# A change to a kernel

A Trainium2 kernel in raw Bass. Each change is traced through the code before it is run; then its result is given, and at the end why.

## The inputs

The reference program's inputs, by name, type and shape:

~~~text
L0_attn_a_x: float32 [2, 1024, 128]
L0_attn_a_Wq: float32 [128, 128]
L0_attn_a_bq: float32 [128]
L0_attn_a_Wk: float32 [128, 128]
L0_attn_a_bk: float32 [128]
L0_attn_a_Wv: float32 [128, 128]
L0_attn_a_bv: float32 [128]
L0_attn_a_Wo: float32 [128, 128]
L0_attn_a_bo: float32 [128]
L0_attn_b_Wq: float32 [128, 128]
L0_attn_b_bq: float32 [128]
L0_attn_b_Wk: float32 [128, 128]
L0_attn_b_bk: float32 [128]
L0_attn_b_Wv: float32 [128, 128]
L0_attn_b_bv: float32 [128]
L0_attn_b_Wo: float32 [128, 128]
L0_attn_b_bo: float32 [128]
L0_ffn_gate_w: float32 [64, 128]
L0_ffn_gate_bias: float32 [64]
L0_ffn_eg_w: float32 [64, 64, 128]
L0_ffn_eu_w: float32 [64, 64, 128]
L0_ffn_ed_w: float32 [64, 128, 64]
L0_ffn_sg_w: float32 [128, 128]
L0_ffn_su_w: float32 [128, 128]
L0_ffn_sd_w: float32 [128, 128]
~~~

## The kernel

This version passes the check below. Parts that the changes do not touch are left out, as marked.

~~~python
from contextlib import ExitStack
import concourse.bass as bass
from concourse import mybir
F32 = mybir.dt.float32
BF16 = mybir.dt.bfloat16
F16 = mybir.dt.float16
I32 = mybir.dt.int32
U32 = mybir.dt.uint32
ACT = mybir.ActivationFunctionType
ALU = mybir.AluOpType
AX = mybir.AxisListType
P = 128
B, S, C = 2, 1024, 128
NT = B * S // P
TB = S // P
H, HD = 16, 8
HG = 4
G = H // HG
NG = B * G
CH = 512
# ... lines 21 to 32 left out
WIN = 32
BAND = P + WIN
# ... lines 35 to 39 left out
def semaphore(nc, env, name):
    env.semaphores.append(nc.alloc_semaphore(name))
    return env.semaphores[-1]
def end_of_layer(nc, env, keep=0):
    nc.clear_and_free_semaphores(env.semaphores[keep:])
    nc.all_engine_barrier()
    env.semaphores = env.semaphores[:keep]
# ... lines 47 to 54 left out
def attend_full(nc, env, tag):
# ... lines 56 to 61 left out
    with ExitStack() as ctx:
        sb = lambda n, s, d: ctx.enter_context(nc.sbuf_tensor(f"{tag}_{n}", s, d))
        ps = lambda n, s, d: ctx.enter_context(nc.psum_tensor(f"{tag}_{n}", s, d))
        sem = lambda n: semaphore(nc, env, f"{tag}_{n}")
# ... lines 66 to 81 left out
        weights = env.weights
        bank = sc
# ... lines 84 to 91 left out
        send = env.sends[0]
        dispatch_semaphores(nc, env, tag + "ds", send)
# ... lines 94 to 121 left out
        def rank_of(n, blk, part):
            of_scalar = lambda e: e[0] == "excess"
            kind = of_scalar(entries(n, blk)[part])
            count = sum(of_scalar(e) == kind for e in entries(n, blk)[:part + 1])
# ... lines 126 to 216 left out
        def _(pe):
            def score(n, k, blk, part):
# ... lines 219 to 226 left out
                mm = pe.matmul(sc_bank(n, i), queries, ks[k][rows, jp, h * CH:(h + 1) * CH],
                               start=True, stop=kind != "excess")
                if kind == "excess":
                    pe.wait_ge(minus_ready, PAIR * n + jp + 1)
                    mm = pe.matmul(sc_bank(n, i), queries, minus[n % 2][jp][rows, :], start=False, stop=True)
                mm.then_inc(sc_done, 1)
            def transposed(n, k, s, jp):
                qh, kc = s // TB, s % TB
                pe.wait_ge(exp_done, n * 2 * STEPS + 2 * s + jp + 1)
                for half in (1, 0):
                    rows = slice(HALF * half, HALF * half + KROWS)
                    mm = pe.matmul(st[jp][:, half, :], ks[k][rows, jp, kc * P:(kc + 1) * P],
                                   qs[k][rows, jp, qh * CH:(qh + 1) * CH], start=True, stop=True)
                    mm.then_inc(st_done, 1)
            def weigh(n, k, s):
# ... lines 242 to 246 left out
                for j in range(HG):
                    mm = pe.matmul(pv[32 * j:32 * j + 32, :], vg[k][:, kc, j, :],
# ... lines 249 to 281 left out
            def stage(r, k, nxt, nxt2):
                n = r * 3 + k
                pe.wait_ge(v_ready, n + 1)
                for s in range(STEPS):
# ... lines 286 to 289 left out
                    blocks = score_blocks(s, k, nxt, nxt2)
# ... lines 291 to 310 left out
        def _(act):
            act.sem_inc(exp_done, FREE)
            def zero_rows(part):
                b, i = part // (ZERO_PARTS // B), part % (ZERO_PARTS // B)
                many = B * BLOCKS // ZERO_PARTS
# ... lines 316 to 435 left out
def attend_banded(nc, env, tag):
# ... lines 437 to 443 left out
    with ExitStack() as ctx:
        sb = lambda n, s, d: ctx.enter_context(nc.sbuf_tensor(f"{tag}_{n}", s, d))
        ps = lambda n, s, d: ctx.enter_context(nc.psum_tensor(f"{tag}_{n}", s, d))
        sem = lambda n: semaphore(nc, env, f"{tag}_{n}")
# ... lines 448 to 456 left out
        bank = [ps(f"side{i}", [P, CH], F32) for i in range(2)]
# ... lines 458 to 465 left out
        send = env.sends[0]
        dispatch_semaphores(nc, env, tag + "ds", send)
# ... lines 468 to 545 left out
        def _(pe):
            def scores(n, k, qt, pr):
                first = 0 if qt else WIN
                rows = slice(HALF * pr, HALF * pr + MAXROW)
                pe.wait_ge(red_done, n * 2 * STEPS + 2 * qt + pr + 1)
                for h in range(2):
                    mm = pe.matmul(sc[pr][:, h * BAND + first:(h + 1) * BAND], qs[k][rows, h, qt * P:(qt + 1) * P],
                                   ks[k][rows, h, qt * P - WIN + first:(qt + 1) * P], start=True, stop=True)
                mm.then_inc(sc_done, 1)
            def weigh(n, k, s):
# ... lines 556 to 559 left out
                for a, b in spans:
                    q0 = s * P + a
                    for j in range(HG):
                        mm = pe.matmul(pv[q0 // CH][32 * j:32 * j + 32, q0 % CH:q0 % CH + b - a], vg[k][:, s, j, :],
                                       prob[(2 * s + j // 2) % 4][:, (j % 2) * BAND + a:(j % 2) * BAND + b],
                                       start=s == 0 or (s == 3 and a > 0), stop=True,
                                       skip_group_check=True)
# ... lines 567 to 584 left out
            second, first = second_batch(), first_batch()
# ... lines 586 to 594 left out
            def stage(r, k, nxt, nxt2):
# ... lines 596 to 602 left out
                for s in range(STEPS):
# ... lines 604 to 610 left out
                    blocks = score_blocks(s, k, nxt, nxt2)
                    for off, kk, qt in blocks:
                        scores(n + off, kk, qt, 0)
                    for h in range(2):
                        for pr in range(2):
                            rows = slice(HALF * pr, HALF * pr + KROWS)
                            mm = pe.matmul(st[pr][:, h * BAND:h * BAND + width], ks[k][rows, h, s * P:(s + 1) * P],
                                           qs[k][rows, h, s * P:s * P + width], start=False, stop=True,
                                           skip_group_check=True)
# ... lines 620 to 633 left out
        def _(act):
# ... lines 635 to 657 left out
            second, first = second_batch(), first_batch()
# ... lines 659 to 685 left out
        def _(dve):
# ... lines 687 to 702 left out
            second, first = second_batch(), first_batch()
            def reduce_tile(n, k, qt, beside=None):
                first = 0 if qt else WIN
# ... lines 706 to 721 left out
            def stage(r, k, nxt, nxt2):
# ... lines 723 to 726 left out
                for s in range(STEPS):
                    blocks = score_blocks(s, k, nxt, nxt2)
# ... lines 729 to 736 left out
def start(nc, env, d):
    env.loaded = [semaphore(nc, env, f"A_loaded{i}") for i in range(3)]
    env.stored = [semaphore(nc, env, f"A_stored{b}") for b in range(B)]
    with ExitStack() as ctx:
        sem = lambda n: semaphore(nc, env, f"start_{n}")
        x_in, x1_in, projections_in, loaded, made, ones_set, keys_set, biased, first_stored = map(sem, (
            "x_in", "x1_in", "projections_in", "loaded", "made", "ones_set", "keys_set", "biased", "first_stored"))
        bank = side_banks(nc, ctx, "start")
        n, v = norm_buffers(nc, ctx, env, "startln"), qkv_buffers(nc, ctx, env, "startqkv")
        second = env.second = norm_buffers(nc, ctx, env, "startln2", (
# ... lines 747 to 827 left out
        def _(pool):
            pool.memset(env.minus_half[:, :], -0.5).then_inc(ones_set, 1)
            for m in (env.ident[:, :], env.ident16[:, :]):
                pool.memset(m, 0.0).then_inc(made, 1)
            pool.wait_ge(made, 2)
            for m in (env.ident, env.ident16):
                pool.affine_select(out=m[:, :], in_=m[:, :], compare_op=ALU.not_equal, fill=1.0, base=0,
                                   pattern=[[-1, P]], channel_multiplier=1).then_inc(made, 1)
            pool.wait_ge(made, 4)
# ... lines 837 to 842 left out
            for m in (mq, mk):
                pool.memset(m[:, :], 0.0).then_inc(made, 1)
            pool.wait_ge(made, 6)
            def keep(m, base, step, multiplier):
                v = m[:, :].rearrange("p (a r) -> p a r", a=2)
                pool.affine_select(out=v, in_=v, compare_op=ALU.is_ge, fill=BARRED, base=base,
                                   pattern=[[0, 2], [step, BAND]], channel_multiplier=multiplier).then_inc(made, 1)
            keep(mq, -1, 1, -1)
            keep(mk, 0, 1, -1)
            pool.wait_ge(made, 8)
            keep(mq, WIN, -1, 1)
            keep(mk, WIN - 1, -1, 1)
            pool.wait_ge(made, 10)
            for m in (env.fresh, env.fresh_groups):
                pool.memset(m[:, :, :], 1.0).then_inc(made, 1)
            pool.wait_ge(made, 12)
            for m in (env.fresh, env.fresh_groups):
                pool.memset(m[:, :, 0:1], 0.0).then_inc(made, 1)
            pool.memset(env.zero[:, :], 0.0).then_inc(made, 1)
            for m in (env.ones, env.before):
# ... lines 863 to 873 stand in the diff
            pool.wait_ge(biased, 1)
def use_projections(env, a):
    env.wqk, env.bqk, env.wv, env.bv = a.wqk, a.bqk, a.wv, a.bv
def use_output(env, a):
    env.wo, env.bo = a.wo, a.bo
def banded_attention(nc, env, tag, held):
    env.stored = [semaphore(nc, env, f"{tag}_stored{b}") for b in range(B)]
    attend_banded(nc, env, tag + "att")
    end_of_layer(nc, env, held)
E, GROUPS, TOPG, TOPK = 64, 8, 4, 6
SHARED = 2
PAIRS = (E + SHARED) // 2
ROWS = SHARED + E
# ... lines 887 to 890 left out
CUT_RING = 3
# ... lines 892 to 894 left out
def splitter(nc, ctx, env, d):
    sb = lambda n, s, t: ctx.enter_context(nc.sbuf_tensor(f"split_{n}", s, t))
    sem = lambda n: semaphore(nc, env, f"split_{n}")
# ... lines 898 to 904 left out
    w.raw_in = [sem(f"raw_in{q}") for q in range(len(PIECES))]
    w.stored = [sem(f"stored{i}") for i in range(CUT_RING)]
    w.topped, w.reduced, w.step, w.scaled, w.high, w.low = map(sem, ("topped", "reduced", "step", "scaled", "high", "low"))
# ... lines 908 to 923 left out
def split_sync(sp, env, w, n):
    for q in pieces_of(n):
        i, j = PIECES[q]
        sp.wait_ge(w.low, q + 1)
        cut, stored = w.cut[q % CUT_RING], w.stored[q % CUT_RING]
# ... lines 929 to 979 left out
def side_banks(nc, ctx, tag):
    return [ctx.enter_context(nc.psum_tensor(f"{tag}_side{i}", [P, CH], F32)) for i in range(3)]
# ... lines 982 to 984 left out
def out_buffers(nc, ctx, env, tag, xb=None):
    sb = lambda n, s: ctx.enter_context(nc.sbuf_tensor(f"{tag}_{n}", s, F32))
# ... lines 987 to 990 left out
    o.ut_done, o.rden_ready, o.att_ready, o.at_done, o.attT_ready, o.out_done, o.xb_ready, o.x_ready = (
        semaphore(nc, env, f"{tag}_{n}") for n in (
# ... lines 993 to 997 left out
def out_tensor(pe, env, o, bank, b):
    def turn(i):
        for h in range(2):
# ... lines 1001 to 1003 left out
            for g in range(G):
                mm = pe.transpose(bank[h][:, g * P:(g + 1) * P], env.u[:, G * b + g, t * P:(t + 1) * P], env.ident[:, :])
            mm.then_inc(o.ut_done, 1)
    def turn_back(i):
# ... lines 1008 to 1010 left out
        for h in range(2):
            mm = pe.transpose(bank[2][:, h * P:(h + 1) * P], o.att[:, h, :], env.ident[:, :])
        mm.then_inc(o.at_done, 1)
    def project(i):
        pe.wait_ge(o.attT_ready, i + 1)
        for h in range(2):
            mm = pe.matmul(bank[2][:, (2 + h) * P:(3 + h) * P], o.attT[:, h, :], env.wo[:, :], start=True, stop=True)
# ... lines 1018 to 1038 left out
def out_vector(dve, env, o, bank, b, copies=False):
# ... lines 1040 to 1051 left out
    def add(i):
# ... lines 1053 to 1076 left out
def out_by_tiles_tensor(pe, env, o, bank, b):
    def turn(t):
        if t:
            pe.wait_ge(o.att_ready, t)
        for g in range(G):
            mm = pe.transpose(bank[0][:, g * P:(g + 1) * P], env.u[:, G * b + g, t * P:(t + 1) * P], env.ident[:, :])
# ... lines 1083 to 1111 left out
def out_by_tiles_vector(dve, env, o, bank, b):
# ... lines 1113 to 1122 left out
    def add(t):
# ... lines 1124 to 1138 left out
def norm_buffers(nc, ctx, env, tag, tiles=None):
    sb = lambda n, s: ctx.enter_context(nc.sbuf_tensor(f"{tag}_{n}", s, F32))
# ... lines 1141 to 1144 left out
    n.step, n.var_ready, n.root_ready, n.xn_ready, n.turned, n.copied = (semaphore(nc, env, f"{tag}_{x}") for x in (
        "step", "var_ready", "root_ready", "xn_ready", "turned", "copied"))
    return n
def norm_of_batch_vector(dve, env, n, b, bank=None):
# ... lines 1149 to 1189 left out
def norm_of_batch_scalar(act, env, n, bank, slots=NORM_SLOTS):
# ... lines 1191 to 1196 left out
def norm_of_batch_tensor(pe, env, n, bank, slots=NORM_SLOTS):
    for _ in range(slots - 2):
        yield
    for c in range(2):
        for t in range(4 * c, 4 * c + 4):
            pe.wait_ge(n.xn_ready, t + 1)
            mm = pe.transpose(bank[c][:, (t % 4) * P:(t % 4 + 1) * P], n.xn[:, t, :], env.ident[:, :])
        mm.then_inc(n.turned, 1)
        yield
def route_buffers(nc, ctx, env, tag, tiles=None):
    sb = lambda n, s, t=F32: ctx.enter_context(nc.sbuf_tensor(f"{tag}_{n}", s, t))
# ... lines 1208 to 1211 left out
    q.lg_done, q.sig_ready, q.step, q.masked_ready, q.inv_ready, q.weighted_ready, q.kept = (
        semaphore(nc, env, f"{tag}_{n}") for n in (
# ... lines 1214 to 1219 left out
        k.gt, k.eq, k.rank, k.keep = marks or (sb(f"{name}_{m}", [P, TB, n], BF16) for m in ("gt", "eq", "rank", "keep"))
        return k
    q.of_groups, q.of_experts = picker("groups", GROUPS), picker("experts", E, marks)
    return q
def route_tensor(pe, env, n, q, bank, slots=ROUTE_SLOTS):
    for c in range(2):
        yield
        pe.wait_ge(n.copied, c + 1 if len(bank) == 3 else 2)
        for t in range(4 * c, 4 * c + 4):
            mm = pe.matmul(bank[-1][:, t * E:(t + 1) * E], n.xnT[:, t * P:(t + 1) * P], env.gate[:, :], start=True, stop=True)
# ... lines 1230 to 1232 left out
def route_scalar(act, env, n, q, bank, b, copies=True, slots=ROUTE_SLOTS):
# ... lines 1234 to 1262 left out
def route_vector(dve, env, n, q, send, lows=None):
    count = [0]
# ... lines 1265 to 1267 left out
    def done(ins):
        goes_on(ins)
        dve.wait_ge(q.step, count[0])
# ... lines 1271 to 1302 left out
    of_groups, of_experts = q.of_groups, q.of_experts
# ... lines 1304 to 1308 left out
    if lows is not None:
# ... lines 1310 to 1314 left out
        for c in range(2):
            cs = slice(lows * S + c * CH, lows * S + (c + 1) * CH)
            dve.wait_ge(env.xh_ready[lows], c + 1)
            dve.tensor_tensor(env.xl[:, cs], n.xnT[:, c * CH:(c + 1) * CH], env.xh[:, cs],
                              ALU.subtract).then_inc(env.xl_ready[lows], 1)
    yield
    dve.wait_ge(q.sig_ready, 1)
    done(dve.scalar_tensor_tensor(q.sc[:, :, :], q.sc[:, :, :], 0.5, env.gate_bias[:, :].rearrange(
        "p (o e) -> p o e", o=1).to_broadcast([P, TB, E]), ALU.mult, ALU.add))
    yield
    done(dve.tensor_reduce(q.gs[:, :, :], q.sc[:, :, :].rearrange("p t (g e) -> p t g e", g=GROUPS), AX.X, ALU.max))
# ... lines 1326 to 1329 left out
    done(dve.tensor_copy(q.gsel[:, :, :], of_groups.keep[:, :, :]))
    yield
    dve.tensor_tensor(square(q.masked), square(q.sc), q.gsel[:, :, :].rearrange(
        "p t (g o) -> p t g o", o=1).to_broadcast([P, TB, GROUPS, GROUPS]), ALU.mult).then_inc(q.masked_ready, 1)
    dve.wait_ge(q.masked_ready, 1)
    yield
    yield from best(of_experts, q.masked)
    done(dve.tensor_reduce(q.total[:, :], of_experts.top8[:, :, 0:TOPK], AX.X, ALU.add))
    done(dve.tensor_scalar(q.total[:, :], q.total[:, :], 1e-8, None, ALU.add))
    done(dve.reciprocal(q.inv[:, :], q.total[:, :]))
    dve.tensor_scalar(q.inv[:, :], q.inv[:, :], env.unscale[:, 4:5], None, ALU.mult).then_inc(q.inv_ready, 1)
    yield
    yield from pick(of_experts, q.masked, E, TOPK, env.fresh, HALVES)
    dve.wait_ge(q.step, count[0])
    dve.sem_inc(q.kept, 1)
    yield
def send_buffers(nc, ctx, tag, row=None):
    sb = lambda n, s, t=F32: ctx.enter_context(nc.sbuf_tensor(f"{tag}_{n}", s, t))
    send = Env()
    send.row = sb("row", [P, TB, 2 * C], F16) if row is None else row
# ... lines 1350 to 1363 stand in the diff
    places = bank[0][:, :].rearrange("p (t e) -> p t e", t=TB)
    pe.wait_ge(q.kept, 1)
    for t in range(TB):
        mm = pe.matmul(bank[1][:, 0:E], env.ones[:, :], keep[:, t, :], start=t == 0, stop=t == TB - 1)
# ... lines 1368 to 1379 stand in the diff
    yield
def dispatch_vector(dve, env, q, send, bank):
    steps = [0]
    def done(ins):
        ins.then_inc(send.step, 1)
        steps[0] += 1
        dve.wait_ge(send.step, steps[0])
# ... lines 1387 to 1402 stand in the diff
        steps[0] += 1
    dve.wait_ge(send.step, steps[0])
    dve.tensor_scalar(send.index[:, :, :], send.top[:, :, :], 1.0, None, ALU.subtract).then_inc(send.index_ready, 1)
    yield
    dve.wait_ge(send.turned, 1)
    done(dve.tensor_scalar(send.row_f[:, :], bank[1][0:1, E:E + P], float(E - 1), 256.0, ALU.min, ALU.mult))
    dve.tensor_copy(send.expert[:, :], send.row_f[:, :]).then_inc(send.expert_ready, 1)
# ... lines 1410 to 1412 left out
    done(dve.tensor_scalar(send.back[:, :, :], send.index[:, :, :], 7, 3, ALU.logical_shift_right, ALU.bitwise_and))
    steps[0] += 1
    dve.wait_ge(send.step, steps[0])
    done(dve.tensor_tensor(send.within[:, :, :], send.within[:, :, :], send.back[:, :, :], ALU.bitwise_or))
    done(dve.tensor_scalar(send.back[:, :, :], send.index[:, :, :], 0x7FFFFE00, None, ALU.bitwise_and))
    dve.tensor_tensor(send.back[:, :, :], send.back[:, :, :], send.within[:, :, :], ALU.bitwise_or).then_inc(send.back_ready, 1)
    dve.wait_ge(send.back_ready, 1)
# ... lines 1420 to 1425 stand in the diff
    if b:
        pool.wait_ge(send.index_ready, 1)
        pool.wait_ge(send.low_ready, 2)
    for t in range(TB):
        for k in range(SLOTS):
            pool.indirect_dma_start(env.slots_in[b], bass.IndirectOffsetOnAxis(
                ap=send.index[:, t, k:k + 1].bitcast(U32), axis=0), send.row[:, t, :], None).then_inc(env.scattered[b], 16)
            yield
def qkv_buffers(nc, ctx, env, tag, tiles=None):
    sb = lambda n, s, t: ctx.enter_context(nc.sbuf_tensor(f"{tag}_{n}", s, t))
    v = Env()
    v.rest, v.part = tiles or (sb("rest", [P, 3, CH], F32), sb("part", [P, 2, 3, S], BF16))
    v.mm_done, v.high_ready, v.rest_ready, v.mid_ready, v.low_ready, v.v_done, v.v_out = (
        semaphore(nc, env, f"{tag}_{x}") for x in (
            "mm_done", "high_ready", "rest_ready", "mid_ready", "low_ready", "v_done", "v_out"))
# ... lines 1441 to 1445 left out
def qkv_tensor(pe, env, n, v, bank):
# ... lines 1447 to 1455 left out
    for c in range(2):
        pe.wait_ge(v.rest_ready, c + 5 - len(bank))
        for t in range(4):
            mm = pe.matmul(bank[c][:, t * P:(t + 1) * P], n.xnT[:, (4 * c + t) * P:(4 * c + t + 1) * P],
# ... lines 1460 to 1480 left out
def store_stacks(sp, env, v, b, which=(0, 1), first_stored=None):
# ... lines 1482 to 1488 left out
def qkv_vector(dve, env, v, bank, b, lows=True):
# ... lines 1490 to 1496 left out
    def low(k):
# ... lines 1498 to 1501 left out
        dve.tensor_tensor(v.part[:, i, LOW[i], c * CH:(c + 1) * CH], v.rest[:, k % 3, :],
                          v.part[:, i, MID[i], c * CH:(c + 1) * CH], ALU.subtract).then_inc(v.low_ready, 1)
    def values(c):
        bias = env.bv[:, :].rearrange("p (a g c) -> p a g c", a=1, g=G).to_broadcast([P, 4, G, HG * HD])
        dve.wait_ge(v.v_done, c + 1)
        dve.tensor_tensor(env.vn[:, G * b:G * b + G, 4 * c:4 * c + 4, :].rearrange("p g a c -> p a g c"),
                          bank[c][:, :].rearrange("p (a g c) -> p a g c", a=4, g=G),
                          bias, ALU.add).then_inc(v.v_out, 1)
# ... lines 1510 to 1526 left out
def qkv_gpsimd(pool, env, v, b):
    for k, (i, c) in enumerate(QK):
        pool.wait_ge(v.rest_ready, k + 1)
        pool.wait_ge(v.mid_ready, k + 1)
        pool.tensor_tensor(v.part[:, i, LOW[i], c * CH:(c + 1) * CH], v.rest[:, k % 3, :],
                           v.part[:, i, MID[i], c * CH:(c + 1) * CH], ALU.subtract).then_inc(v.low_ready, 1)
        yield
# ... lines 1534 to 1540 stand in the diff
        pool.indirect_dma_start(rows[:, k, :], None, env.slots_out[j // TB], bass.IndirectOffsetOnAxis(
            ap=env.sends[j // TB].back[:, j % TB, k:k + 1].bitcast(U32), axis=0)).then_inc(done, 16)
def combine_tile(dve, env, j, rows, step, before, done):
    for k in range(SLOTS):
        if k:
            dve.wait_ge(step, before + k)
        dve.scalar_tensor_tensor(env.x[:, j, :], rows[:, k, :], env.sends[j // TB].weight[:, j % TB, k:k + 1],
                                 env.x[:, j, :], ALU.mult, ALU.add).then_inc(done if k == SLOTS - 1 else step, 1)
def experts(nc, env, tag, last):
    N = B * QUADS
    with ExitStack() as ctx:
        sb = lambda n, s, t: ctx.enter_context(nc.sbuf_tensor(f"{tag}_{n}", s, t))
        ps = lambda n, s, t: ctx.enter_context(nc.psum_tensor(f"{tag}_{n}", s, t))
        sem = lambda n: semaphore(nc, env, f"{tag}_{n}")
        spare = [env.queries[:, i, :, :].rearrange("p j t -> p (j t)") for i in range(3)]
        first, shared_w = sb("first", [P, E * 2 * P], F16), sb("shared", [P, 6, P], F16)
        second = env.u[:, :, :].rearrange("p n t -> p (n t)").bitcast(F16)
# ... lines 1558 to 1561 left out
        turned = [sb(f"turned{i}", [P, CH], F16) for i in range(2)]
        rows_out = [env.vn[:, 2 * i:2 * i + 2, :, :].rearrange("p n t c -> p (n t c)") for i in range(OUT_RING)]
        rows_back = [sb(f"rows_back{i}", [P, SLOTS, C], F32) for i in range(BACK_RING)]
        under = sb("under", [P, E], F32)
        ident_h = sb("ident_h", [P, P], F16)
        shared_sil, shared_hid = spare[1].bitcast(F32)[:, 0:CH], spare[1].bitcast(F32)[:, CH:2 * CH]
        shared_high, shared_low = ([spare[2].bitcast(F16)[:, (2 * w + i) * CH:(2 * w + i + 1) * CH] for i in range(2)] for w in range(2))
        gu = [ps(f"gu{i}", [P, CH], F32) for i in range(2)]
        y = [ps(f"y{i}", [P, CH], F32) for i in range(2)]
# ... lines 1571 to 1578 stand in the diff
        rows_loaded = [sem(f"rows_loaded{i}") for i in range(X_RING)]
        stored = [sem(f"rows_stored{i}") for i in range(OUT_RING)]
        gathered = [sem(f"gathered{i}") for i in range(BACK_RING)]
        env.scattered = [sem(f"scattered{b}") for b in range(B)]
        o, n1, q1 = (out_buffers(nc, ctx, env, tag + "o"), norm_buffers(nc, ctx, env, tag + "ln"),
                     route_buffers(nc, ctx, env, tag + "rt"))
        sends = env.sends
        dispatch_semaphores(nc, env, tag + "ds", sends[1])
# ... lines 1587 to 1591 left out
        stores_before = lambda i, r: len(range(r, i, OUT_RING))
        @block.sync
        def _(sp):
            def load_quad(i):
                b, g = i // QUADS, i % QUADS
                if g == 0:
                    sp.wait_ge(env.scattered[b], ALL_SENT)
                if i >= X_RING:
                    sp.wait_ge(gu_done, i - X_RING + 1)
                sp.dma_start_transpose(rows_in[i % X_RING][:, :, :],
                                       env.slots_in[b][g * CH:(g + 1) * CH, :]).then_inc(rows_loaded[i % X_RING], 16)
            for i in range(2):
                for h in range(2):
                    sp.dma_start(shared_w[:, 2 * i + h, :].rearrange("p (e c) -> p e c", e=SHARED),
                                 env.first_d[:, 0:SHARED, i, HALF * h:HALF * h + HALF]).then_inc(shared_in, 16)
            sp.dma_start(shared_w[:, 4:6, :].rearrange("p a c -> p (a c)"), env.shared_d).then_inc(shared_in, 16)
            sp.dma_start(first[:, :], env.first_d[:, SHARED:ROWS, :, :].rearrange("p e i c -> p (e i c)")).then_inc(first_in, 16)
            pairs = env.second_d.rearrange("p j e c -> p (j e c)")
            sp.dma_start(second[:, 0:E * P], pairs[:, 0:E * P]).then_inc(second_in, 16)
            sp.wait_ge(o.ut_done, TB)
            sp.dma_start(second[:, E * P:2 * E * P], pairs[:, E * P:2 * E * P]).then_inc(second_in, 16)
            for i in range(N):
# ... lines 1614 to 1620 left out
            else:
                store_stacks(sp, env, v2, 0)
                sp.wait_ge(env.stored[0], STORES)
                load_group(sp, env, 0, 0)
        @block.tensor
        def _(pe):
            of_block = {}
            def weights_of(i):
# ... lines 1629 to 1638 stand in the diff
                    pe.wait_ge(sends[1].expert_ready, 1)
                if g in GROUPS_OF_QUADS:
                    weights_of(i)
                pe.wait_ge(rows_loaded[i % X_RING], 16 * (i // X_RING + 1))
                if i >= 2:
# ... lines 1644 to 1650 stand in the diff
                    pe.matmul(to, x[:, 0, rows], w[:, 1, :, :], start=False, stop=False)
                    mm = pe.matmul(to, x[:, 1, rows], w[:, 0, :, :], start=False, stop=True)
                mm.then_inc(gu_done, 1)
            def turn(i):
                pe.wait_ge(high_ready, i + 1)
                pe.wait_ge(low_ready, i + 1)
                if i >= 2:
                    pe.wait_ge(turned_ready, i - 1)
                for j in range(4):
                    mm = pe.transpose(flip[i % 2][:, j * P:(j + 1) * P],
                                      parts[i % 2][:, j, :, :].rearrange("p a c -> p (a c)"), ident_h[:, :])
                mm.then_inc(flipped, 1)
            def down(i):
                if i == 0:
# ... lines 1665 to 1673 stand in the diff
                mm.then_inc(y_done, 1)
            def shared(c):
                b, cs = c // 2, slice(c * CH, (c + 1) * CH)
                if c == 0:
                    pe.wait_ge(shared_in, 16 * 5)
# ... lines 1679 to 1683 left out
                for i, done in enumerate((s_gate, s_up)):
# ... lines 1685 to 1687 left out
                    pe.matmul(gu[i][:, :], low, env.xh[:, cs], start=False, stop=True).then_inc(done, 1)
            def shared_back(c):
# ... lines 1690 to 1693 left out
                for t in range(4):
# ... lines 1695 to 1697 left out
                    mm = pe.matmul(to, shared_low[c % 2][:, rows], shared_w[:, 4, :], start=False, stop=True)
                mm.then_inc(s_down, 1)
            def before():
# ... lines 1701 to 1703 left out
                yield from dispatch_tensor(pe, env, q1, sends[1], bank)
# ... lines 1705 to 1711 left out
            pe.wait_ge(first_in, 16)
            pe.wait_ge(s_hid, NC)
            pe.wait_ge(s_added, NC)
            for i in range(N + 3):
                if i < N:
                    gate_up(i)
                if 2 <= i < N + 2:
# ... lines 1719 to 1725 left out
        def _(act):
            def silu(i):
                act.wait_ge(gu_done, i + 1)
                if i >= 2:
                    act.wait_ge(hid_ready, i - 1)
                act.activation(sil[i % 2][:, :, :], gu[i % 2][:, :].rearrange("p (j g c) -> p j g c", j=4, g=2)[:, :, 0, :],
                               ACT.Silu, scale=env.unscale[:, 0:1]).then_inc(sil_ready, 1)
            def high_part(i):
                act.wait_ge(hid_ready, i + 1)
                if i >= 2:
                    act.wait_ge(flipped, i - 1)
                act.copy(parts[i % 2][:, :, 0, :], hid[i % 2][:, :, :]).then_inc(high_ready, 1)
            def copy_turned(i):
                act.wait_ge(flipped, i + 1)
                if i >= 2:
                    act.wait_ge(y_done, i - 1)
                act.copy(turned[i % 2][:, :], flip[i % 2]).then_inc(turned_ready, 1)
            def evict(i):
# ... lines 1744 to 1753 stand in the diff
                act.wait_ge(s_gate, c + 1)
                if c:
                    act.wait_ge(s_hid, c)
                act.activation(shared_sil, gu[0][:, :], ACT.Silu, scale=env.unscale[:, 0:1]).then_inc(s_sil, 1)
# ... lines 1758 to 1760 left out
                act.copy(shared_high[c % 2], shared_hid).then_inc(s_high, 1)
# ... lines 1762 to 1768 left out
            for i in range(N + 5):
                if i < N:
                    silu(i)
                if 1 <= i < N + 1:
                    high_part(i - 1)
                if i >= 5:
# ... lines 1775 to 1781 stand in the diff
                rest_of(qkv_scalar(act, env, v2, bank, 0))
                act.wait_ge(env.stored[0], STORES)
                load_group(act, env, 1, 1)
        @block.vector
        def _(dve):
            steps = [0]
            def gate_times_up(i):
                dve.wait_ge(sil_ready, i + 1)
                if i >= 2:
                    dve.wait_ge(high_ready, i - 1)
                    dve.wait_ge(low_ready, i - 1)
                dve.scalar_tensor_tensor(hid[i % 2][:, :, :], gu[i % 2][:, :].rearrange("p (j g c) -> p j g c", j=4, g=2)[:, :, 1, :],
                                         env.unscale[:, 5:6], sil[i % 2][:, :, :], ALU.mult, ALU.mult).then_inc(hid_ready, 1)
            def low_part(i):
                dve.wait_ge(high_ready, i + 1)
# ... lines 1797 to 1802 stand in the diff
                    dve.wait_ge(extracted, TB * SLOTS * b + i)
                dve.scalar_tensor_tensor(under[:, :], send.place[:, t, :], send.top[:, t, k:k + 1], send.weighted[:, t, :],
                                         ALU.is_equal, ALU.mult, accum_out=send.weight[:, t, k:k + 1]).then_inc(extracted, 1)
# ... lines 1806 to 1810 left out
            def shared(c):
# ... lines 1812 to 1816 left out
                dve.scalar_tensor_tensor(shared_hid, gu[1][:, :], env.unscale[:, 5:6], shared_sil,
                                         ALU.mult, ALU.mult).then_inc(s_hid, 1)
# ... lines 1819 to 1822 left out
                dve.tensor_tensor(shared_low[c % 2], shared_hid, shared_high[c % 2], ALU.subtract).then_inc(s_low, 1)
            def add_shared(c):
                dve.wait_ge(s_down, c + 1)
                xs = env.x[:, 4 * c:4 * c + 4, :].rearrange("p t c -> p (t c)")
                dve.scalar_tensor_tensor(xs, y[c % 2][:, :], env.unscale[:, 4:5], xs, ALU.mult, ALU.add).then_inc(s_added, 1)
            dve.tensor_copy(ident_h[:, :], env.ident[:, :]).then_inc(ident_ready, 1)
            def before():
# ... lines 1830 to 1832 left out
                yield from route_vector(dve, env, n1, q1, sends[1], 1)
                yield from dispatch_vector(dve, env, q1, sends[1], bank)
            rest_of(before())
            for c in range(NC + 1):
                if c < NC:
                    shared(c)
# ... lines 1839 to 1849 stand in the diff
                            extract(i // QUADS, j)
                if i >= QUADS + 9 and (i - QUADS) % 3 == 0 and (i - QUADS - 9) // 3 < TB:
                    combine((i - QUADS - 9) // 3)
            if not last:
                dve.wait_ge(combined, TB)
                rest_of(norm_of_batch_vector(dve, env, n2, 0))
                for r in range(OUT_RING):
                    dve.wait_ge(stored[r], 16 * stores_before(N, r))
# ... lines 1858 to 1861 left out
        def _(pool):
            def gather(j):
                if j == TB:
                    pool.wait_ge(sends[1].back_ready, 1)
                if j % TB == 0:
                    for r in range(OUT_RING):
                        pool.wait_ge(stored[r], 16 * stores_before(QUADS * (j // TB + 1), r))
# ... lines 1869 to 1871 left out
            rows = scatter_rows(pool, env, sends[0], 0)
# ... lines 1873 to 1876 left out
            weigh_gpsimd(pool, q1, sends[1])
            rest_of(scatter_rows(pool, env, sends[1], 1))
# ... lines 1879 to 1883 left out
    env.xh_ready, env.xl_ready = ([semaphore(nc, env, f"{tag}_{n}{b}") for b in range(B)] for n in ("xh_ready", "xl_ready"))
def transformer(nc, d, out):
    env = Env()
    with ExitStack() as ctx:
        sb = lambda n, s, t: ctx.enter_context(nc.sbuf_tensor(n, s, t))
        env.semaphores = []
        env.x = sb("x_res", [P, NT, C], F32)
        env.ident = sb("ident", [P, P], F32)
        env.ident16 = sb("ident16", [P, P], BF16)
        env.masks = [sb(f"mask{i}", [P, 2 * BAND], BF16) for i in range(2)]
        env.gate = sb("gate_w", [P, E], F32)
        env.gate_bias = sb("gate_b", [P, E], F32)
        env.fresh = sb("fresh", [P, TB, E], BF16)
        env.fresh_groups = sb("fresh_g", [P, TB, GROUPS], BF16)
        env.minus_half = sb("minus_half", [P, TB], F32)
        env.unscale = sb("unscale", [P, 6], F32)
# ... lines 1900 to 1905 stand in the diff
            a.tag = tag
            a.wqk = sb(tag + "_wqk", [P, 2, C], F32)
            a.bqk = sb(tag + "_bqk", [P, 2], F32)
# ... lines 1909 to 1913 left out
        env.sp_passed, env.pool_passed = (ctx.enter_context(nc.semaphore(n)) for n in ("sp_passed", "pool_passed"))
        env.zeroed = ctx.enter_context(nc.semaphore("zeroed"))
        env.queries = sb("qs", [P, 3, PAIR, S], BF16)
        env.qs = [env.queries[:, i, :, :] for i in range(3)]
        env.ks = [sb(f"ks{i}", [P, PAIR, S], BF16) for i in range(3)]
        env.sources, env.out = d, out
        env.u = sb("u", [P, NG, S], F32)
        env.vn = sb("vn", [P, NG, TB, HG * HD], F32)
        env.vg = [sb(f"vg{i}", [P, TB, HG, VW], F32) for i in range(3)]
        env.stack = nc.dram_tensor("stack", [2, NG, 3, HD * HG, S], BF16).ap()
        env.stackn = env.stack.rearrange("w n s (d j) t -> w n (s d) (j t)", d=HD)
        env.first_d = nc.dram_tensor("first", [P, ROWS, 2, P], F16).ap()
        env.second_d = nc.dram_tensor("second", [P, E // 2, 2, 2 * P], F16).ap()
        env.shared_d = nc.dram_tensor("shared", [P, 2 * P], F16).ap()
        env.slots_in = [nc.dram_tensor(f"slots_in{b}", [BLOCKS * P, 2 * C], F16).ap() for b in range(B)]
        env.slots_out = [nc.dram_tensor(f"slots_out{b}", [BLOCKS * P, C], F32).ap() for b in range(B)]
# ... lines 1930 to 1935 stand in the diff
            env.weights = splitter(nc, attention, env, d)
            use_projections(env, env.a)
            use_output(env, env.a)
# ... lines 1939 to 1941 left out
        env.sends.append(send_buffers(nc, ctx, "send1", env.qs[0].rearrange("p j t -> p (j t)").bitcast(F16).rearrange(
            "p (t c) -> p t c", t=TB)))
        env.stored = [semaphore(nc, env, f"M1_stored{b}") for b in range(B)]
        env.loaded = b_loaded
# ... lines 1946 to 1986 left out
~~~

## The check

Each version is built for the chip and then run in the instruction-level simulator with its race detector on. The run must end, and the outputs must be finite and agree with the reference within bounds. A version can fail by a data race, a semaphore race, a deadlock, NaN or inf, wrong values, a read of memory that it has not written, or a refusal by the build. The simulator fills memory that was never written with NaN and refuses most reads of bytes that still belong to an earlier tile. The race detector takes semaphore waits and drains, with what follows from them, as order. Queue order serves between TensorE's matmuls and transposes, except in the row-tile case below; on another engine it does not order a compute instruction's write after an earlier compute instruction's read, whatever the distance. It also counts as data races, when nothing orders them, two engines on one PSUM bank and 32-partition quadrant, reads included; two matmuls from different row tiles of one tiling mode into one bank and quadrant; and two Pool instructions in which different Q7 cores both read or both write the same 16 partitions, the cores being counted from each operand's start partition. A wait on an engine's compute instruction covers its earlier compute instructions. Most reads of SBUF or PSUM bytes last written under another tensor's name are refused, padding included.

## Change 1, to the kernel above

~~~diff
--- before.py
+++ after.py
@@ -863,11 +863,18 @@
                 pool.memset(m[:, :], 1.0).then_inc(made, 1)
             pool.memset(env.ones_row[:, :], 1.0).then_inc(made, 1)
             pool.iota(env.number_i[:, :], [[0, 1]], base=0, channel_multiplier=1).then_inc(made, 1)
-            pool.wait_ge(made, 19)
+            pool.iota(env.expert_i[:, :], [[1, E]], base=0, channel_multiplier=0).then_inc(made, 1)
+            pool.wait_ge(made, 20)
             pool.affine_select(out=env.before[:, :], in_=env.before[:, :], compare_op=ALU.is_gt, fill=0.0, base=0,
                                pattern=[[1, P]], channel_multiplier=-1).then_inc(made, 1)
             pool.tensor_copy(env.number[:, :], env.number_i[:, :]).then_inc(made, 1)
-            pool.wait_ge(made, 21)
+            pool.tensor_copy(env.expert_row[:, :], env.expert_i[:, :]).then_inc(made, 1)
+            pool.tensor_copy(env.offset_row[:, :], env.expert_i[:, :]).then_inc(made, 1)
+            pool.tensor_scalar(env.big[:, :], env.ident16[:, :], BIG, None, ALU.mult).then_inc(made, 1)
+            pool.wait_ge(made, 25)
+            pool.tensor_scalar(env.offset_row[:, :], env.offset_row[:, :], -float(P), float(P * (E - 1)),
+                               ALU.mult, ALU.add).then_inc(made, 1)
+            pool.wait_ge(made, 26)
             rest_of(norm_of_batch_gpsimd(pool, env, second))
             pool.wait_ge(loaded, 16 * OTHERS)
             pool.tensor_scalar(env.gate_bias[:, :], env.gate_bias[:, :], 0.5, None, ALU.add).then_inc(biased, 1)
@@ -1350,14 +1357,14 @@
     send.place, send.weighted = sb("place", [P, TB, E]), sb("weighted", [P, TB, E])
     send.top, send.index, send.weight = sb("top", [P, TB, 8]), sb("index", [P, TB, 8], I32), sb("weight", [P, TB, 8])
     send.count, send.blocks, send.ends = sb("count", [P, E], I32), sb("blocks", [P, E]), sb("ends", [P, E])
-    send.base, send.below, send.under = sb("base", [P, E], BF16), sb("below", [P, 1]), sb("under", [P, E])
+    send.jump, send.below, send.under = sb("jump", [P, E]), sb("below", [P, 1]), send.blocks
     send.back, send.within = sb("back", [P, TB, 8], I32), send.count[:, :].rearrange("p (t k) -> p t k", t=TB)
     send.row_f, send.expert = sb("row_f", [1, P]), sb("expert", [1, P], I32)
     return send
 def dispatch_semaphores(nc, env, tag, send):
-    (send.high_ready, send.low_ready, send.counted, send.step, send.base_ready, send.ranked, send.below_ready,
+    (send.high_ready, send.low_ready, send.counted, send.step, send.over_ready, send.ranked, send.below_ready,
      send.turned, send.place_ready, send.index_ready, send.expert_ready, send.back_ready) = (semaphore(nc, env, f"{tag}_{n}") for n in (
-        "high_ready", "low_ready", "counted", "step", "base_ready", "ranked", "below_ready", "turned", "place_ready",
+        "high_ready", "low_ready", "counted", "step", "over_ready", "ranked", "below_ready", "turned", "place_ready",
         "index_ready", "expert_ready", "back_ready"))
 def dispatch_tensor(pe, env, q, send, bank):
     keep = q.of_experts.keep
@@ -1368,12 +1375,14 @@
     mm.then_inc(send.counted, 1)
     pe.matmul(places, env.before[:, :], keep[:, :, :], start=True, stop=False, skip_group_check=True)
     for t in range(TB - 1):
-        pe.matmul(places[:, t + 1:TB, :], env.ones[:, :], keep[:, t:t + 1, :].to_broadcast([P, TB - 1 - t, E]),
-                  start=False, stop=False, skip_group_check=True)
-    yield
-    pe.wait_ge(send.base_ready, 1)
-    pe.matmul(places, env.ones[:, :], send.base[:, :].rearrange("p (o e) -> p o e", o=1).to_broadcast([P, TB, E]),
-              start=False, stop=True, skip_group_check=True).then_inc(send.ranked, 1)
+        mm = pe.matmul(places[:, t + 1:TB, :], env.ones[:, :], keep[:, t:t + 1, :].to_broadcast([P, TB - 1 - t, E]),
+                       start=False, stop=t == TB - 2, skip_group_check=True)
+    mm.then_inc(send.counted, 1)
+    yield
+    pe.wait_ge(send.over_ready, 1)
+    pe.matmul(places, env.ones[:, :], env.expert_row[:, :].rearrange("p (o e) -> p o e", o=1).to_broadcast([P, TB, E]),
+              start=False, stop=False, skip_group_check=True)
+    pe.matmul(places, env.big[:, :], keep[:, :, :], start=False, stop=True, skip_group_check=True).then_inc(send.ranked, 1)
     yield
     pe.wait_ge(send.below_ready, 1)
     pe.matmul(bank[1][0:1, E:E + P], send.below[:, :], env.ident[:, :], start=True, stop=True).then_inc(send.turned, 1)
@@ -1387,16 +1396,23 @@
     dve.wait_ge(send.counted, 1)
     done(dve.tensor_scalar(send.count[:, :], bank[1][:, 0:E], float(P - 1), None, ALU.add))
     done(dve.tensor_scalar(send.count[:, :], send.count[:, :], 0x7FFFFF80, None, ALU.bitwise_and))
-    done(dve.tensor_scalar(send.blocks[:, :], send.count[:, :], 1.0 / P, None, ALU.mult))
+    done(dve.tensor_scalar(send.blocks[:, :], send.count[:, :], 1.0 / P, -1.0, ALU.mult, ALU.add))
+    done(dve.tensor_scalar(send.blocks[:, :], send.blocks[:, :], 0.0, None, ALU.max))
     done(dve.tensor_tensor_scan(send.ends[:, :], env.ones_row[:, :], send.blocks[:, :], 0.0, ALU.mult, ALU.add))
-    dve.tensor_tensor(send.base[:, :], send.ends[:, :], send.blocks[:, :], ALU.subtract).then_inc(send.base_ready, 1)
+    done(dve.tensor_tensor(send.jump[:, :], send.ends[:, :], send.blocks[:, :], ALU.subtract))
+    done(dve.scalar_tensor_tensor(send.jump[:, :], send.jump[:, :], float(P), env.offset_row[:, :], ALU.mult, ALU.add))
+    dve.wait_ge(send.counted, 2)
+    dve.scalar_tensor_tensor(send.place[:, :, :], bank[0][:, :].rearrange("p (t e) -> p t e", t=TB), float(P),
+                             send.jump[:, :].rearrange("p (o e) -> p o e", o=1).to_broadcast([P, TB, E]),
+                             ALU.is_ge, ALU.mult).then_inc(send.over_ready, 1)
     yield
     done(dve.tensor_scalar(send.under[:, :], send.ends[:, :], env.number[:, 0:1], None, ALU.is_le))
     dve.tensor_reduce(send.below[:, :], send.under[:, :], AX.X, ALU.add).then_inc(send.below_ready, 1)
     yield
+    dve.wait_ge(send.over_ready, 1)
     dve.wait_ge(send.ranked, 1)
-    dve.scalar_tensor_tensor(send.place[:, :, :], bank[0][:, :].rearrange("p (t e) -> p t e", t=TB), 1.0,
-                             q.of_experts.keep[:, :, :], ALU.add, ALU.mult).then_inc(send.place_ready, 1)
+    dve.scalar_tensor_tensor(send.place[:, :, :], bank[0][:, :].rearrange("p (t e) -> p t e", t=TB), 1.0 - BIG,
+                             send.place[:, :, :], ALU.add, ALU.add).then_inc(send.place_ready, 1)
     dve.wait_ge(send.place_ready, 1)
     for t in range(TB):
         dve.max(send.top[:, t, :], send.place[:, t, :]).then_inc(send.step, 1)
@@ -1420,6 +1436,8 @@
     yield
 BLOCKS = 112
 QUADS = BLOCKS // 4
+FIXED = E // 4
+BIG = 32768.0
 ZERO_PARTS = 2 * (NG - 1)
 def scatter_rows(pool, env, send, b):
     pool.wait_ge(env.zeroed, 16 * ZERO_PARTS)
@@ -1534,7 +1552,7 @@
 X_RING, OUT_RING, BACK_RING = 5, 4, 3
 EARLY = 5
 LATE_SLOTS = (2, 4, 2)
-GROUPS_OF_QUADS = {0: 4, 4: 6, 10: 6, 16: 6, 22: 6}
+GROUPS_OF_QUADS = {16: 6, 22: 6}
 ALL_SENT = 16 * TB * SLOTS
 def gather_tile(pool, env, j, rows, done):
     for k in range(SLOTS):
@@ -1571,8 +1589,9 @@
         bank = side_banks(nc, ctx, tag)
         flip = [bank[i][:, :].bitcast(F16)[:, 0:CH] for i in range(2)]
         (first_in, second_in, shared_in, gu_done, sil_ready, hid_ready, high_ready, low_ready, flipped, turned_ready,
-         y_done, y_out) = map(sem, ("first_in", "second_in", "shared_in", "gu_done", "sil_ready", "hid_ready", "high_ready",
-                                    "low_ready", "flipped", "turned_ready", "y_done", "y_out"))
+         y_done) = map(sem, ("first_in", "second_in", "shared_in", "gu_done", "sil_ready", "hid_ready", "high_ready",
+                                    "low_ready", "flipped", "turned_ready", "y_done"))
+        y_out = [sem(f"y_out{i}") for i in range(2)]
         (s_gate, s_up, s_sil, s_hid, s_high, s_low, s_down, s_added, ident_ready, extracted, combine_step, combined,
          out_done) = map(sem, ("s_gate", "s_up", "s_sil", "s_hid", "s_high", "s_low", "s_down", "s_added", "ident_ready",
                                "extracted", "combine_step", "combined", "out_done"))
@@ -1629,10 +1648,16 @@
                 b, g = i // QUADS, i % QUADS
                 many = 4 * GROUPS_OF_QUADS[g]
                 blocks = range(4 * i, 4 * i + many)
+                f = g - FIXED
                 handles = [pe.alloc_register(f"{tag}_expert{j}") for j in blocks]
-                pe.load(handles, sends[b].expert[0:1, 4 * g:4 * g + many])
+                pe.load(handles, sends[b].expert[0:1, 4 * f:4 * f + many])
                 for j, h in zip(blocks, handles):
                     of_block[j] = pe.snap(h, donate=True, min_val=0, max_val=(E - 1) * 2 * P)
+            def weights(t, i, j):
+                g = i % QUADS
+                if g < FIXED:
+                    return t[:, (4 * g + j) * 2 * P:(4 * g + j + 1) * 2 * P]
+                return t[:, bass.ds(of_block[4 * i + j], 2 * P)]
             def gate_up(i):
                 b, g = i // QUADS, i % QUADS
                 if i == QUADS:
@@ -1644,7 +1669,7 @@
                     pe.wait_ge(hid_ready, i - 1)
                 x = rows_in[i % X_RING]
                 for j in range(4):
-                    w = first[:, bass.ds(of_block[4 * i + j], 2 * P)].rearrange("p (g h c) -> p h g c", g=2, h=2)
+                    w = weights(first, i, j).rearrange("p (g h c) -> p h g c", g=2, h=2)
                     to = gu[i % 2][:, j * P:(j + 1) * P].rearrange("p (g c) -> p g c", g=2)
                     rows = slice(j * P, (j + 1) * P)
                     pe.matmul(to, x[:, 0, rows], w[:, 0, :, :], start=True, stop=False)
@@ -1665,9 +1690,9 @@
                     pe.wait_ge(second_in, 32)
                 pe.wait_ge(turned_ready, i + 1)
                 if i >= 2:
-                    pe.wait_ge(y_out, i - 1)
+                    pe.wait_ge(y_out[i % 2], i // 2)
                 for j in range(4):
-                    w = second[:, bass.ds(of_block[4 * i + j], 2 * P)]
+                    w = weights(second, i, j)
                     to, rows = y[i % 2][:, j * P:(j + 1) * P], turned[i % 2][:, j * P:(j + 1) * P]
                     pe.matmul(to, rows, w[:, 0:P], start=True, stop=False)
                     mm = pe.matmul(to, rows, w[:, P:2 * P], start=False, stop=True)
@@ -1744,10 +1769,10 @@
                 act.wait_ge(y_done, i + 1)
                 if i >= OUT_RING:
                     act.wait_ge(stored[i % OUT_RING], 16 * (i // OUT_RING))
-                act.copy(rows_out[i % OUT_RING], y[i % 2][:, :]).then_inc(y_out, 1)
+                act.copy(rows_out[i % OUT_RING], y[i % 2][:, :]).then_inc(y_out[i % 2], 1)
             def store(i):
                 b, g = i // QUADS, i % QUADS
-                act.wait_ge(y_out, i + 1)
+                act.wait_ge(y_out[i % 2], i // 2 + 1)
                 act.dma_start(env.slots_out[b][g * CH:(g + 1) * CH, :].rearrange("(p a) c -> p a c", p=P),
                               rows_out[i % OUT_RING].rearrange("p (a c) -> p a c", a=4)).then_inc(stored[i % OUT_RING], 16)
             def shared(c):
@@ -1775,7 +1800,7 @@
                     store(i - 5)
                 if 2 <= i < N + 2:
                     copy_turned(i - 2)
-                if 4 <= i < N + 4:
+                if 4 <= i < N + 4 and i % 2 == 0:
                     evict(i - 4)
             if not last:
                 rest_of(norm_of_batch_scalar(act, env, n2, bank))
@@ -1797,6 +1822,11 @@
                 dve.wait_ge(hid_ready, i + 1)
                 dve.tensor_tensor(parts[i % 2][:, :, 1, :], hid[i % 2][:, :, :], parts[i % 2][:, :, 0, :],
                                   ALU.subtract).then_inc(low_ready, 1)
+            def evict(i):
+                dve.wait_ge(y_done, i + 1)
+                if i >= OUT_RING:
+                    dve.wait_ge(stored[i % OUT_RING], 16 * (i // OUT_RING))
+                dve.tensor_copy(rows_out[i % OUT_RING], y[i % 2][:, :]).then_inc(y_out[i % 2], 1)
             def extract(b, i):
                 send, t, k = sends[b], i // SLOTS, i % SLOTS
                 if i or b:
@@ -1839,11 +1869,13 @@
                 if c:
                     add_shared(c - 1)
             dve.wait_ge(q1.weighted_ready, 1)
-            for i in range(N + 3):
+            for i in range(N + 4):
                 if i < N:
                     gate_times_up(i)
                 if 1 <= i < N + 1:
                     low_part(i - 1)
+                if 4 <= i and i % 2:
+                    evict(i - 4)
                 if i < N:
                     for j in range(2 * (i % QUADS), 2 * (i % QUADS) + 2):
                         if j < TB * SLOTS:
@@ -1900,6 +1932,8 @@
         env.zero = sb("zero", [P, 2 * C], F16)
         env.ones, env.before = sb("ones", [P, P], BF16), sb("before", [P, P], BF16)
         env.ones_row = sb("ones_row", [P, E], F32)
+        env.expert_row = sb("expert_row", [P, E], BF16)
+        env.offset_row, env.big = sb("offset_row", [P, E], F32), sb("big", [P, P], BF16)
         env.number_i, env.number = sb("number_i", [P, 1], I32), sb("number", [P, 1], F32)
         env.a, env.b = Env(), Env()
         for tag, a in (("a", env.a), ("b", env.b)):
@@ -1930,6 +1964,7 @@
         env.xhl = sb("xhl", [P, 2, B * S], F16)
         env.xh, env.xl = env.xhl[:, 0, :], env.xhl[:, 1, :]
         env.sends = [send_buffers(nc, ctx, "send0")]
+        env.expert_i = env.sends[0].count
         moe_semaphores(nc, env, "M1")
         held = len(env.semaphores)
         with ExitStack() as attention:
~~~

### Trace

1. Hunks in order.
- `start`, Pool: a second iota, two copies, a bf16 scaled identity `big`, an in-place `offset_row`; waits 19/21 become 20/25/26.
- `send_buffers`: `jump` replaces `base`; `under` aliases `blocks`; `over_ready` replaces `base_ready`.
- `dispatch_tensor`: a second `counted` increment and two closing matmuls on `bank[0]`.
- `dispatch_vector`: excess blocks only, `jump`, an early read of `bank[0]`, a new `place`.
- Constants `FIXED`=16, `BIG`, `GROUPS_OF_QUADS`.
- `experts`: `y_out` per parity; static weight slices for quads below 16; odd evictions on the Vector queue, whose loop gains a trip.
- `transformer`: three constant buffers; `expert_i` is `sends[0].count`.

2. The count of `made`. After 12, two memsets of column 0 give 14, `zero` 15, `ones` and `before` 17, `ones_row` 18, `number_i` 19, and the new iota 20. This agrees with `wait_ge(made, 20)`. Then `affine_select` 21, `number` 22, `expert_row` 23, `offset_row` 24, `big` 25, and the in-place scale 26. Every read follows a wait on its producer: `expert_i` at 20, `ident16` after earlier waits, `offset_row` at 25. All operands start at partition 0, so each Q7 core keeps its own 16 partitions. Waits of other engines on `made` are left out.

3. Does `expert_i` collide with `count`? It is the same tensor object, so no name differs. Pool finishes its reads by `made` 25 in `start`; the Vector queue writes `count` in a dispatch inside an attention layer. The call site of `start` is left out; `end_of_layer` has an `all_engine_barrier`. `env.sends` is assigned before the attention stack opens, and `use_projections`, which `start`'s QKV work needs, comes after it, so the attribute exists. Nothing printed shows a clash.

4. Space: three constants add 128 + 256 + 256 = 640 bytes a partition. Each send gains 128 with `jump` over `base` and loses 256 with `under`, so two sends give back 256. Growth is 384 bytes; the total cannot be formed from printed lines.

5. PE dispatch. `counted` reaches 1 at the last count matmul and 2 at the t=6 rank matmul. The Trainium skill's TensorE page says matmuls complete in program order, so 1 cannot come from the second increment. The Vector queue reads `bank[1]` after 1 and `bank[0]` only after 2. Can PE write `bank[0]` during that read? `pe.wait_ge(send.over_ready, 1)` precedes the `expert_row` matmul, and `over_ready` is raised by the reading instruction. Closed.

6. Does accumulation survive the middle `stop`? The first matmul has `start=True` over all 512 columns; later ones have `start=False`. The PSUM page says `last_mm` has no observable effect and that a synchronised read in the middle of a group is allowed. The bits remain set, so 128·e and the `BIG` term add. The matmuls carry `skip_group_check=True`.

7. Vector chain. `blocks` = ceil(c/128)-1, clamped at 0; c=0 gives -1, then 0. Each step is wrapped in `done`, which waits for completion, so the scan, subtract and in-place `jump` are ordered. `under` overwrites `blocks` after the subtract that last reads it has passed `done`. The early `place` write raises `over_ready`, and `dve.wait_ge(send.over_ready, 1)` comes before its re-read. Each such instruction has one PSUM input and SBUF output, which is legal.

8. Values. For a kept row of expert e with rank r below 128: PSUM holds r + 128e + 32768; adding 1-32768 gives r + 128e + 1, so slot 128e + r, in fixed block e. For r at or above 128, `jump` = 128·x + 128(63-e), with x the excess blocks before e; the slot is r + 8064 + 128x = 8192 + (r-128) + 128x, the excess area. An unkept entry is at most 1-32768+1024+8064+6144, below zero, so six positive values remain on top. Slots 6 and 7 now hold negative indices, while scatter and gather use only k below SLOTS, 6 by the routing `TOPK`. All numbers are integers exact in fp32, and 32768 and 0..63 are exact in bf16.

9. Capacity: 1024·6 = 6144 rows give at most 48 excess blocks; 64 + 48 = 112 = `BLOCKS`. `below` counts `ends <= p`, hence the expert of excess block p. Quad 16 loads `expert[0:1, 0:24]`, quad 22 loads 24:48, 24 handles each as before. Quads 16 to 27 are covered; for batch 1 the `expert_ready` wait at i=28 precedes the load at i=44.

10. Static slices: quad 0, j=0 takes 0:256; quad 15, j=3 takes 16128:16384, the end of `first` and of `second` (8·1024·2 = 16384). The loads place expert e at 256e in both. `first_in` and `second_in` are still waited on.

11. Evictions, N=56. ACT takes i=4..58 even, quads 0..54; Vector takes i=5..59 odd, quads 1..55, which the extra trip to 59 supplies. `down(2)` waits `y_out[0]`≥1, `down(3)` `y_out[1]`≥1, `down(55)` `y_out[1]`≥27, which is evict(53). `store(55)` waits 28. Correct throughout.

12. Is `rows_out` raced? Slots i%4 keep parity, so one engine writes each; its reuse waits `stored` ≥ 16·(i//4). ACT and Vector read y[0] and y[1], separate full banks, and PE writes only after the same-parity eviction.

13. Could the queues lock? Vector trip i needs `down(i-4)`, apparently PE trip i-1 (lines left out), fed by copy_turned in ACT trip i-2, and store(i-8), ACT trip i-3. ACT trip i stores quad i-5, evicted in Vector trip i-1, which needs silu of trip i-1. Each of these dependences goes back; at i=59 no combine falls due, and 58 was already in range. No cycle.

14. Weighing: no fault was met. The riskiest access is the mid-group read of `bank[0]`, closed by `dve.wait_ge(send.counted, 2)` and `pe.wait_ge(send.over_ready, 1)`. Left-out waits on `made` and the unseen call site of `start` leave a small remainder. The forecast is a pass.

Verdict before the run: it passes the check (chance of passing: 83 in 100).

### Result

The version passed the check.

## Why change 1 passed

A near version failed with a semaphore race:

~~~text
SemaphoreRace: DVE (I-11398) increments semaphore 123:M1ex_y_out from 53 to 54 and is not ordered after Activation (I-10356)'s wait for it >= 53, which can be met by Activation (I-10354) (incremented it to 53) and also by this update: on hardware the wait may pass after either.
~~~

From that version to this one:

~~~diff
--- before.py
+++ after.py
@@ -1590,6 +1590,7 @@
         flip = [bank[i][:, :].bitcast(F16)[:, 0:CH] for i in range(2)]
         (first_in, second_in, shared_in, gu_done, sil_ready, hid_ready, high_ready, low_ready, flipped, turned_ready,
-         y_done, y_out) = map(sem, ("first_in", "second_in", "shared_in", "gu_done", "sil_ready", "hid_ready", "high_ready",
-                                    "low_ready", "flipped", "turned_ready", "y_done", "y_out"))
+         y_done) = map(sem, ("first_in", "second_in", "shared_in", "gu_done", "sil_ready", "hid_ready", "high_ready",
+                                    "low_ready", "flipped", "turned_ready", "y_done"))
+        y_out = [sem(f"y_out{i}") for i in range(2)]
         (s_gate, s_up, s_sil, s_hid, s_high, s_low, s_down, s_added, ident_ready, extracted, combine_step, combined,
          out_done) = map(sem, ("s_gate", "s_up", "s_sil", "s_hid", "s_high", "s_low", "s_down", "s_added", "ident_ready",
@@ -1690,5 +1691,5 @@
                 pe.wait_ge(turned_ready, i + 1)
                 if i >= 2:
-                    pe.wait_ge(y_out, i - 1)
+                    pe.wait_ge(y_out[i % 2], i // 2)
                 for j in range(4):
                     w = weights(second, i, j)
@@ -1769,8 +1770,8 @@
                 if i >= OUT_RING:
                     act.wait_ge(stored[i % OUT_RING], 16 * (i // OUT_RING))
-                act.copy(rows_out[i % OUT_RING], y[i % 2][:, :]).then_inc(y_out, 1)
+                act.copy(rows_out[i % OUT_RING], y[i % 2][:, :]).then_inc(y_out[i % 2], 1)
             def store(i):
                 b, g = i // QUADS, i % QUADS
-                act.wait_ge(y_out, i + 1)
+                act.wait_ge(y_out[i % 2], i // 2 + 1)
                 act.dma_start(env.slots_out[b][g * CH:(g + 1) * CH, :].rearrange("(p a) c -> p a c", p=P),
                               rows_out[i % OUT_RING].rearrange("p (a c) -> p a c", a=4)).then_inc(stored[i % OUT_RING], 16)
@@ -1826,5 +1827,5 @@
                 if i >= OUT_RING:
                     dve.wait_ge(stored[i % OUT_RING], 16 * (i // OUT_RING))
-                dve.tensor_copy(rows_out[i % OUT_RING], y[i % 2][:, :]).then_inc(y_out, 1)
+                dve.tensor_copy(rows_out[i % OUT_RING], y[i % 2][:, :]).then_inc(y_out[i % 2], 1)
             def extract(b, i):
                 send, t, k = sends[b], i // SLOTS, i % SLOTS
~~~

The easiest break was the eviction of `y`, now shared by two engines. ACT evicts even quads under `if 4 <= i < N + 4 and i % 2 == 0`, and the Vector queue evicts odd ones under `if 4 <= i and i % 2`.

The rule, taken from the message, is that a wait must not be reachable by different increments that nothing orders. In the near version both copies raised one `y_out`. The wait for >= 53 on Activation is likely that of `store(52)`, whose value was `i + 1`. It could be met by the Activation increment to 53, likely `evict(52)`. It could also be met by DVE's update, likely `evict(53)`, reported as 53 to 54. `evict(53)` itself waits only on `y_done` and on `stored` for an earlier quad in its own slot, and the Vector queue's earlier waits reach Activation only up to `high_part(55)`, which is issued before `evict(52)`, so nothing orders it after that wait or after the increment of `evict(52)`, which the wait counts.

`y_out = [sem(f"y_out{i}") for i in range(2)]` with `.then_inc(y_out[i % 2], 1)` in both evictions keeps this right: `y_out[0]` is raised only by ACT and `y_out[1]` only by the Vector queue. The counts follow: `store` waits `i // 2 + 1`, so 27 for quad 52 and 28 for quad 55. `down` waits `i // 2`, so 27 for quad 55, which is `evict(53)`.

What the near version does on a chip was not run.

The trace in hindsight. The forecast was right. Step 11 decided it: it gives even quads to ACT and odd ones to the Vector queue, and its waits of 1, 27 and 28 recount correctly. It treated `y_out` as a matter of counts and did not say that each semaphore has one incrementing engine, which is the point the near version's message turns on; step 14 named the `bank[0]` read as riskiest instead. Step 8 took `SLOTS` as 6 from `TOPK`, and step 13 placed `down` in trips that are left out. Step 3 rested on the unseen call site of `start`, and step 4 could form no space total. The pass settles these doubts for the simulator and the build only.

To carry over. When a change splits the work behind one completion semaphore between two engines, check for each wait which engines' increments can reach its value, and that each increment it does not count is ordered after the wait or after the increments it counts, besides checking that the totals agree.
